# A change to a kernel

A Trainium2 kernel in raw Bass for eight cores. Each change is traced through the code before it is run; then its result is given, and at the end why.

## The inputs

From the reference program:

~~~python
kernel_name = 'mk_cond_resid_d2_seqx_r8_51d876'
~~~

The reference program's inputs, by name, type and shape, before any split over the cores:

~~~text
x: float32 [8, 128, 256]
cond_2048: float32 [8, 256]
L0_cond_Wq: float32 [128, 128]
L0_cond_Wo: float32 [128, 128]
L1_cond_ada_w: float32 [256, 1536]
L1_cond_ada_b: float32 [1536]
L1_cond_qkv_w: float32 [256, 6144]
L1_cond_qkv_b: float32 [6144]
L1_cond_out_w: float32 [2048, 256]
L1_cond_out_b: float32 [256]
L1_cond_ffn_w1: float32 [256, 1024]
L1_cond_ffn_b1: float32 [1024]
L1_cond_ffn_w2: float32 [1024, 256]
L1_cond_ffn_b2: float32 [256]
~~~

## The kernel

This version passes the check below. Parts that the changes do not touch are left out, as marked.

~~~python
from contextlib import ExitStack
import concourse.bass as bass
from concourse import mybir
F32 = mybir.dt.float32
F32R = mybir.dt.float32r
ALU = mybir.AluOpType
ACT = mybir.ActivationFunctionType
AX = mybir.AxisListType
P = 128
CORES = 8
T = 256
D = 128
NH0, DK = 8, 16
NH1, DH = 16, 128
DIM, INNER, MLP = T, NH1 * DH, 4 * T
KT = DIM // P
# ... lines 17 to 26 stand in the diff
MB = MLP // P
RAW = 4
AT = 4
# ... lines 30 to 56 stand in the diff
            return ctx.enter_context(nc.sbuf_tensor(name, shape, dt))
        semaphores = {}
        def s(name):
# ... lines 60 to 72 stand in the diff
        mod_b = sb("mod_b", [P, 8])
        gate_bc = sb("gate_bc", [P, 2, DIM])
        gate_bias = sb("gate_bias", [P, 2, DIM])
        minus_half = sb("minus_half", [P, 1])
        stats = sb("stats", [P, 2, 6])
# ... lines 78 to 108 stand in the diff
        raw = sb("raw", [P, RAW, 2 * HPG * DH])
        wv_h = sb("wv_h", [P, GROUPS, KT, HPG * DH], F32R)
        wv_l = sb("wv_l", [P, GROUPS, KT, HPG * DH], F32R)
        wo_h = sb("wo_h", [P, GROUPS, HPG, DIM], F32R)
        wo_l = sb("wo_l", [P, GROUPS, HPG, DIM], F32R)
        x1_h = sb("x1_h", [P, KT, D], F32R)
        x1_l = sb("x1_l", [P, KT, D], F32R)
        qk = sb("qk", [P, 2, 4, D])
        v_sb = sb("v_sb", [P, 2, HPG * DH])
        nmax1 = sb("nmax1", [P, 2, 2])
        nmax1_s = sb("nmax1_s", [P, 2, 2])
        sum1 = sb("sum1", [P, 2, 2])
        inv1 = sb("inv1", [P, 2, 2])
        x2 = sb("x2", [P, DIM])
# ... lines 123 to 148 stand in the diff
        bank_t, bank_o = (banks[5], banks[0]), banks[7]
        bank_a = [banks[6]] * (PAIRS - 2) + [banks[1], banks[2]]
        bank_x2 = banks[3:5]
        bank_h = [banks[i] for i in (0, 1, 2, 5)]
        bank_f = banks[6]
# ... lines 154 to 162 left out
        def ln_rstd(pool, l):
            pool.wait_ge(s(f"ln_moments{l}"), 1)
            pool.tensor_scalar(var_eps[:, l:l + 1], moments[:, l, 1:2], LN_EPS, None, ALU.add).then_inc(s(f"ln_eps{l}"), 1)
# ... lines 166 to 168 left out
        def ln_normal(dve, l, src):
            dve.wait_ge(s(f"ln_rstd{l}"), 1)
            dve.tensor_scalar(xn[:, :], src[:, :], moments[:, l, 0:1], rstd[:, l:l + 1],
                              ALU.subtract, ALU.mult).then_inc(s(f"ln_normal{l}"), 1)
        def ln_turn(pe, l, bank):
            pe.wait_ge(s(f"ln_normal{l}"), 1)
            for k in range(KT):
                pe.transpose(bank[k][:, 0:P], xn[:, k * P:(k + 1) * P], ident[:, :]).then_inc(s(f"ln_turned{l}"), 1)
        def ln_modulate_act(act, l, bank, dst):
            act.wait_ge(s("modulation"), l + 1)
            act.wait_ge(s(f"ln_turned{l}"), 1)
            act.activation(dst[:, 0, :], bank[0][:, 0:P], ACT.Identity, bias=mod[:, 4 * l:4 * l + 1],
                           scale=mod[:, 4 * l + 2:4 * l + 3]).then_inc(s(f"ln_modulated{l}"), 1)
        def ln_modulate_dve(dve, l, bank, dst):
            dve.wait_ge(s("modulation"), l + 1)
            dve.wait_ge(s(f"ln_turned{l}"), 2)
            dve.tensor_scalar(dst[:, 1, :], bank[1][:, 0:P], mod[:, 4 * l + 3:4 * l + 4], mod[:, 4 * l + 1:4 * l + 2],
                              ALU.mult, ALU.add).then_inc(s(f"ln_modulated{l}"), 1)
# ... lines 187 to 192 left out
        def _(sp):
            def load_qk(p):
                sp.dma_start(wqk[:, p, :, :, :].rearrange("p k w n -> p (k w n)"), w_qk[p])\
                  .then_inc(s(f"ld_qk{p}"), 16)
            def load_chunk(i):
                if i >= RAW:
# ... lines 199 to 208 stand in the diff
            sp.dma_start(w_o[:, :, :, :], wo_t).then_inc(s("ld_w_o"), 16)
            load_qk(0)
            load_chunk(1)
            sp.dma_start(rows_bc[:, :], rows.partition_broadcast(P)).then_inc(s("ld_rows"), 16)
            load_qk(1)
# ... lines 214 to 217 left out
            for p in range(3, PAIRS):
# ... lines 219 to 221 left out
                if p == W2_AFTER:
                    sp.wait_ge(s("weighed"), 2)
                    sp.dma_start(w2.rearrange("p m n -> p (m n)"), w_2).then_inc(s("ld_w2"), 16)
            sp.dma_start(w1.rearrange("p k n -> p (k n)"), w_1).then_inc(s("ld_w1"), 16)
            sp.wait_ge(s("result"), 1)
            sp.dma_start(out, result[:, :]).then_inc(s("stored"), 16)
# ... lines 228 to 246 stand in the diff
            for l in range(2):
                last = pool.tensor_scalar(mod_b[:, 4 * l:4 * l + 4], tab[:, ADA_B + 6 * l:ADA_B + 6 * l + 4], 1.0, 0.0,
                                          ALU.mult, ALU.add)
            last.then_inc(s("mod_b_copied"), 1)
# ... lines 251 to 265 stand in the diff
                hi, lo = (t[:, g, :, :].rearrange("p a n -> p (a n)") for t in (hi, lo))
                pool.wait_ge(s(f"ld_chunk{i}"), 16)
                if what == "o":
                    whole = raw[:, i % RAW, :].rearrange("p (j n) -> p j n", j=HPG)
                    pool.tensor_tensor(whole, whole, gate_bc[:, 0, :].unsqueeze(1).to_broadcast([P, HPG, DIM]), ALU.mult)\
                        .then_inc(s("weights_gated"), 1)
                    pool.wait_ge(s("weights_gated"), g + 1)
                pool.tensor_scalar(hi, raw[:, i % RAW, :], 1.0, 0.0, ALU.mult, ALU.add).then_inc(s("weights_high"), 1)
                pool.wait_ge(s("weights_high"), i + 1)
                pool.tensor_tensor(lo, raw[:, i % RAW, :], hi.bitcast(F32), ALU.subtract)\
# ... lines 276 to 279 left out
            pool.wait_ge(s("gates_read"), 1)
            pool.wait_ge(s("ld_rows"), 16)
            pool.tensor_tensor(gate_bc[:, :, :].rearrange("p g n -> p (g n)"), gate_bc[:, :, :].rearrange("p g n -> p (g n)"),
                               rows_bc[:, GATE_ROWS:GATE_ROWS + 2 * DIM], ALU.add).then_inc(s("gates"), 1)
            pool.wait_ge(s("gates"), 1)
            for i in range(3, len(CHUNKS)):
                split(i)
            for i in range(SPLIT_MB // 2):
# ... lines 288 to 291 left out
                pool.tensor_scalar(w2_h[:, two, :], w2[:, two, :], 1.0, 0.0, ALU.mult, ALU.add).then_inc(s("w2_high"), 1)
                pool.wait_ge(s("w2_high"), i + 1)
                pool.tensor_tensor(w2_l[:, two, :], w2[:, two, :], w2_h[:, two, :].bitcast(F32), ALU.subtract)\
                    .then_inc(s("w2_split"), 1)
            ln_rstd(pool, 1)
            pool.wait_ge(s("x_base"), 1)
            pool.tensor_tensor(x_base[:, :], x_base[:, :], x2[:, :], ALU.add).then_inc(s("x_base"), 1)
        @blk.tensor
        def _(pe):
# ... lines 301 to 352 stand in the diff
                    for k in range(KT):
                        mm = pe.matmul(bank_mod[l][:, i:i + 1], ada[:, k, col * P:(col + 1) * P], temb[:, k:k + 1],
                                       start=(k == 0), stop=(k == KT - 1))
                mm.then_inc(s("modulation_products"), 1)
            def gates(k):
                if k == 0:
                    pe.wait_ge(s("temb_wide"), 1)
                pe.matmul(bank_gates[:, :].rearrange("p (g n) -> p g n", g=2), temb_wide[:, k, :],
                          ada[:, k, :].rearrange("p (h g n) -> p h g n", h=2, g=3)[:, :, 2, :],
                          start=(k == 0), stop=(k == KT - 1)).then_inc(s("gate_products"), 1)
            def weigh(bank, a, k, columns):
                for half in range(2):
                    for j in range(4):
                        h = 4 * a + j
                        mm = pe.matmul(bank[32 * j:32 * j + 32, 0:P], columns(k, h, half),
# ... lines 368 to 385 stand in the diff
            def project(a):
# ... lines 387 to 443 stand in the diff
                    pe.wait_ge(s("qk_biased"), p - 1)
                for w in range(4):
                    for k in range(KT):
                        mm = pe.matmul(bank_qk[p % 2][:, w * D:(w + 1) * D], wqk[:, p, k, w, :], x1[:, k, :],
                                       start=(k == 0), stop=(k == KT - 1))
                mm.then_inc(s("qk_products"), 1)
            def project_v(g):
# ... lines 451 to 456 stand in the diff
                    mm = three(pe, bank_v[:, :], x1_h[:, k, :], x1_l[:, k, :], wv_h[:, g, k, :], wv_l[:, g, k, :],
                               k == 0, k == KT - 1)
                mm.then_inc(s("v_products"), 1)
            def scores(p):
                if p >= 2:
                    pe.wait_ge(s("exps1"), p - 1)
                pe.wait_ge(s("qk_biased"), p + 1)
                for a in range(2):
                    mm = pe.matmul(bank_s[p % 2][:, a * D:(a + 1) * D], qk[:, p % 2, 2 * a, :], qk[:, p % 2, 2 * a + 1, :],
                                   start=True, stop=True)
                mm.then_inc(s("scores"), 1)
            def turn(p):
                pe.wait_ge(s("probs"), p + 1)
                if 1 <= p < PAIRS - 1:
                    pe.wait_ge(s("probs_t"), p)
                for a in range(2):
                    mm = pe.transpose(bank_t[p // (PAIRS - 1)][:, a * D:(a + 1) * D], prob[:, p % 2, a, :], ident[:, :])
                mm.then_inc(s("probs_turned"), 1)
# ... lines 475 to 483 stand in the diff
                    mm = pe.matmul(bank_a[p][:, a * D:(a + 1) * D], v_sb[:, (p // 2) % 2, j * DH:(j + 1) * DH],
                                   prob_t[:, p % 2, a * D:(a + 1) * D], start=True, stop=True)
                mm.then_inc(s("attended"), 1)
            def out_project(p):
                pe.wait_ge(s("attention_low"), p + 1)
                if p % 2 == 0:
                    pe.wait_ge(s("weights_split"), chunk_no("o", p // 2) + 1)
                for a in range(2):
                    j = 2 * (p % 2) + a
                    if p < PAIRS - 1:
                        mm = three(pe, bank_o[:, 0:DIM], at_h[:, p % AT, a, :], at_l[:, p % AT, a, :],
                                   wo_h[:, p // 2, j, :], wo_l[:, p // 2, j, :], p == 0 and a == 0, False)
                    else:
                        mm = pe.matmul(bank_o[:, 0:DIM], at_last[:, a, :], last_w_o[:, j, :], start=False, stop=(a == 1))
                mm.then_inc(s("out_products"), 1)
            pe.wait_ge(s("ln_modulated0"), KT)
# ... lines 500 to 504 left out
            for p in range(PAIRS - 2):
# ... lines 506 to 513 left out
            turn(PAIRS - 2)
            out_project(PAIRS - 5)
            attend(PAIRS - 2)
            out_project(PAIRS - 4)
            turn(PAIRS - 1)
            out_project(PAIRS - 3)
            attend(PAIRS - 1)
# ... lines 521 to 529 stand in the diff
                    pe.wait_ge(s("ld_w1"), 16)
                if m >= len(bank_h):
                    pe.wait_ge(s("hidden"), m - len(bank_h) + 1)
                for k in range(KT):
                    mm = pe.matmul(bank_h[m % len(bank_h)][:, 0:D], w1[:, k, m * P:(m + 1) * P], x2_t[:, k, :],
                                   start=(k == 0), stop=(k == KT - 1))
                mm.then_inc(s("hidden_products"), 1)
            def ffn_out(m):
                start, stop = m == 0, m == MB - 1
                if m < SPLIT_MB:
                    pe.wait_ge(s("w2_split"), m // 2 + 1)
                    pe.wait_ge(s("hidden_low"), m + 1)
                    three(pe, bank_f[:, 0:DIM], hidden_h[:, m, :], hidden_l[:, m, :], w2_h[:, m, :], w2_l[:, m, :],
                          start, stop)
                else:
                    pe.wait_ge(s("w2_gated"), m // 2 + 1)
                    pe.wait_ge(s("hidden"), m + 1)
                    mm = pe.matmul(bank_f[:, 0:DIM], hidden[:, m, :], w2[:, m, :], start=start, stop=stop)
                if m == MB - 1:
                    mm.then_inc(s("ffn_products"), 1)
            for m in range(3):
                ffn_in(m)
            for m in range(MB):
                if m + 3 < MB:
                    ffn_in(m + 3)
# ... lines 555 to 574 stand in the diff
                act.wait_ge(s("value_columns_zeroed"), 1)
                v = bank_values[:, 0:2 * P].rearrange("p (k h e) -> p k h e", k=2, h=NH0)
                for half in range(2):
                    for k in range(2):
                        last = act.activation(v_cols[:, k, :, half, 16 * half:16 * half + 16], v[:, k, :, :], ACT.Copy)
                last.then_inc(s("value_columns"), 1)
# ... lines 581 to 592 stand in the diff
                    act.wait_ge(s("out_products"), p - AT + 1)
                for a in range(2):
                    h = 2 * p + a
                    last = act.activation(at_h[:, p % AT, a, :], bank_a[p][:, a * D:(a + 1) * D], ACT.Identity,
                                          bias=qkv_b[:, 2 * NH1 + h:2 * NH1 + h + 1], scale=1.0)
                last.then_inc(s("attention_high"), 1)
            def softmax_exp(p):
# ... lines 600 to 603 left out
                for a in range(2):
                    last = act.activation(prob[:, p % 2, a, :], bank_s[p % 2][:, a * D:(a + 1) * D], ACT.Exp,
                                          bias=nmax1_s[:, p % 2, a:a + 1], scale=SCALE1, accum_out=sum1[:, p % 2, a:a + 1])
                last.then_inc(s("exps1"), 1)
            def values_out(g):
# ... lines 609 to 611 left out
                act.activation(v_sb[:, g % 2, :], bank_v[:, :], ACT.Copy).then_inc(s("v_read"), 1)
            def probs_out(p):
# ... lines 614 to 616 left out
                act.activation(prob_t[:, p % 2, :], bank_t[p // (PAIRS - 1)][:, 0:2 * D], ACT.Copy).then_inc(s("probs_t"), 1)
# ... lines 618 to 620 left out
            for p in range(PAIRS - 2):
# ... lines 622 to 625 left out
                if p == PAIRS - 3:
                    probs_out(PAIRS - 2)
                softmax_exp(p + 2)
            attention_high(PAIRS - 2)
            probs_out(PAIRS - 1)
            act.activation(warm[:, 1:2], nmax1_s[:, 0, 0:1], ACT.Gelu)
            ln_modulate_act(act, 1, bank_x2, x2_t)
            for m in range(MB):
                act.wait_ge(s("hidden_products"), m + 1)
                act.activation(hidden[:, m, :], bank_h[m % len(bank_h)][:, 0:D], ACT.Gelu,
# ... lines 636 to 679 stand in the diff
                dve.reciprocal(inv_sum0[:, a, :], bank_sums[a][:, 0:P]).then_inc(s("inverse_sums"), 1)
                dve.wait_ge(s("inverse_sums"), a + 1)
                dve.wait_ge(s("weighed"), a + 1)
                dve.tensor_tensor(context0[:, a, :], bank_context[a][:, 0:P], inv_sum0[:, a, :], ALU.mult)\
                   .then_inc(s("normalised"), 1)
            def modulation(l):
                dve.wait_ge(s("modulation_products"), l + 1)
                if l == 0:
# ... lines 688 to 712 stand in the diff
            dve.tensor_tensor(xm[:, :], bank_out0[:, 0:T], x_in[:, :], ALU.add).then_inc(s("layer0_out"), 1)
            ln_moments(dve, 0, xm, s("layer0_out"))
            ln_normal(dve, 0, xm)
            modulation(0)
            ln_modulate_dve(dve, 0, bank_x1, x1)
            dve.wait_ge(s("x1_high"), 1)
            dve.tensor_tensor(x1_l[:, :, :], x1[:, :, :], x1_h[:, :, :].bitcast(F32), ALU.subtract)\
               .then_inc(s("x1_low"), 1)
            def qk_biased(p):
# ... lines 722 to 724 left out
                bias = qkv_b[:, 0:2 * NH1].rearrange("p (w h) -> p h w", w=2)[:, 2 * p:2 * p + 2, :]
                dve.tensor_tensor(qk[:, p % 2, :, :].rearrange("p (a w) n -> p a w n", a=2),
                                  bank_qk[p % 2][:, :].rearrange("p (a w n) -> p a w n", a=2, w=2),
                                  bias.unsqueeze(3).to_broadcast([P, 2, 2, D]), ALU.add).then_inc(s("qk_biased"), 1)
            def softmax_max(p):
                dve.wait_ge(s("scores"), p + 1)
                dve.tensor_reduce(nmax1[:, p % 2, :], bank_s[p % 2][:, 0:2 * D].rearrange("p (a t) -> p a t", a=2),
                                  AX.X, ALU.max, negate=True).then_inc(s("row_max1"), 1)
# ... lines 733 to 735 left out
                dve.tensor_scalar(nmax1_s[:, p % 2, :], nmax1[:, p % 2, :], SCALE1, None, ALU.mult)\
                   .then_inc(s("row_max_scaled1"), 1)
            def softmax_divide(p):
# ... lines 739 to 741 left out
                dve.tensor_tensor(prob[:, p % 2, :, :], prob[:, p % 2, :, :],
                                  inv1[:, p % 2, :].unsqueeze(2).to_broadcast([P, 2, D]), ALU.mult)\
                   .then_inc(s("probs"), 1)
            def attention_low(p):
                dve.wait_ge(s("attention_high"), p + 1)
                for a in range(2):
                    h = 2 * p + a
                    last = dve.scalar_tensor_tensor(out=at_l[:, p % AT, a, :], in0=bank_a[p][:, a * D:(a + 1) * D],
                                                    scalar=qkv_b[:, 2 * NH1 + h:2 * NH1 + h + 1],
                                                    in1=at_h[:, p % AT, a, :].bitcast(F32), op0=ALU.add, op1=ALU.subtract)
                last.then_inc(s("attention_low"), 1)
            def attention_whole(p):
                dve.wait_ge(s("attended"), p + 1)
                dve.tensor_tensor(at_last[:, :, :], bank_a[p][:, 0:2 * D].rearrange("p (a n) -> p a n", a=2),
                                  qkv_b[:, 2 * NH1 + 2 * p:2 * NH1 + 2 * p + 2].unsqueeze(2).to_broadcast([P, 2, D]),
                                  ALU.add).then_inc(s("attention_low"), 1)
# ... lines 758 to 764 left out
            def gate_biases():
                dve.wait_ge(s("gates"), 1)
                dve.tensor_tensor(gate_bias[:, :, :], gate_bc[:, :, :],
                                  rows_bc[:, OUT_B_ROW:].rearrange("p (g n) -> p g n", g=2), ALU.mult)\
                   .then_inc(s("gate_bias"), 1)
            def gate_w2(i):
# ... lines 771 to 773 left out
                dve.tensor_tensor(w2[:, two, :], w2[:, two, :], gate_bc[:, 1, :].unsqueeze(1).to_broadcast([P, 2, DIM]),
                                  ALU.mult).then_inc(s("w2_gated"), 1)
            def residuals():
                dve.wait_ge(s("gate_bias"), 1)
                dve.tensor_tensor(x_gate[:, :], xm[:, :], gate_bias[:, 0, :], ALU.add).then_inc(s("x_gate"), 1)
                dve.tensor_tensor(x_base[:, :], xm[:, :], gate_bias[:, 1, :], ALU.add).then_inc(s("x_base"), 1)
            for p in range(PAIRS - 2):
# ... lines 781 to 784 left out
                elif p <= MB // 2:
# ... lines 786 to 791 left out
            attention_low(PAIRS - 2)
            attention_whole(PAIRS - 1)
            dve.wait_ge(s("out_products"), PAIRS)
            dve.wait_ge(s("x_gate"), 1)
            dve.tensor_tensor(x2[:, :], bank_o[:, 0:DIM], x_gate[:, :], ALU.add).then_inc(s("attention_out"), 1)
# ... lines 797 to 799 left out
            ln_modulate_dve(dve, 1, bank_x2, x2_t)
            for m in range(SPLIT_MB):
                dve.wait_ge(s("hidden"), m + 1)
                dve.tensor_copy(hidden_h[:, m, :], hidden[:, m, :]).then_inc(s("hidden_high"), 1)
                dve.wait_ge(s("hidden_high"), m + 1)
                dve.tensor_tensor(hidden_l[:, m, :], hidden[:, m, :], hidden_h[:, m, :].bitcast(F32), ALU.subtract)\
                   .then_inc(s("hidden_low"), 1)
            dve.wait_ge(s("ffn_products"), 1)
            dve.wait_ge(s("x_base"), 2)
            dve.tensor_tensor(result[:, :], bank_f[:, 0:DIM], x_base[:, :], ALU.add).then_inc(s("result"), 1)
def lay_out(inputs):
    import numpy as np
    c = np.ascontiguousarray
# ... lines 813 to 820 stand in the diff
    qkv = i["L1_cond_qkv_w"].reshape(KT, P, 3, NH1, DH)
    w_qk = qkv[:, :, 0:2].reshape(KT, P, 2, PAIRS, 2, DH).transpose(3, 1, 0, 4, 2, 5).reshape(PAIRS, P, KT * 4 * DH)
# ... lines 823 to 829 stand in the diff
        "w_2": c(i["L1_cond_ffn_w2"].reshape(MB, P, DIM).transpose(1, 0, 2).reshape(P, MB * DIM)),
        "rows": np.concatenate([i["L1_cond_ada_b"][2 * DIM:3 * DIM], i["L1_cond_ada_b"][5 * DIM:6 * DIM],
                                i["L1_cond_out_b"], i["L1_cond_ffn_b2"]]),
# ... lines 833 to 842 stand in the diff
    import concourse.bacc as bacc
    from concourse.bass_utils import run_bass_kernel_spmd
    nc = bacc.Bacc("TRN2", target_bir_lowering=False, num_devices=CORES)
    cores = lay_out(inputs)
    aps = {n: nc.dram_tensor(n + "_dram", a.shape, mybir.dt.from_np(a.dtype), kind="ExternalInput").ap()
           for n, a in cores[0].items()}
    aps["out"] = nc.dram_tensor("out_dram", (D, DIM), F32, kind="ExternalOutput").ap()
    build_program(nc, **aps)
    result = run_bass_kernel_spmd(nc, [{n + "_dram": a for n, a in core.items()} for core in cores],
                                  core_ids=list(range(CORES)))
    return np.stack([result.results[b]["out_dram"] for b in range(CORES)])
~~~

## The check

Each version is built for the chip and then run in the instruction-level simulator with its race detector on. The run must end, and the outputs must be finite and agree with the reference within bounds. A version can fail by a data race, a semaphore race, a deadlock, NaN or inf, wrong values, a read of memory that it has not written, or a refusal by the build. The simulator fills memory that was never written with NaN and refuses most reads of bytes that still belong to an earlier tile.

## Change 1, to the kernel above

~~~diff
--- before.py
+++ after.py
@@ -17,10 +17,11 @@
 NEG = 1e30
 LN_EPS = 1e-6
 SCALE1 = float(DH) ** -0.5
-HEAD_ROWS = 64
-MASK_ROW = 3 * DK
-MAX_ROW = MASK_ROW + 3
-HEAD_PAIRS = NH0 // 2
+HEAD_ROWS = 32
+MASK_ROW = DK
+MAX_ROW = DK + 1
+TILES = 2
+TILE_HEADS = NH0 // TILES
 PAIRS = NH1 // 2
 HPG = 4
 GROUPS = NH1 // HPG
@@ -30,27 +31,22 @@
 W2_AFTER = 3
 V_STEPS = (0, 3, 5)
 SPLIT_MB = MB - 2
-BUSY = (8, 2, 2, 1, 1, 3, 1, 4, 3)
-ROLES, TEMB, ADA_B, QKV_B, B1 = 0, 7, 9, 21, 69
-TABLE = 77
+BUSY = (10, 2, 2, 4, 3)
+X_IN, MASK, W_REP = 0, T, 2 * T
+FRONT = 2 * T + TILES * P
+ROLES, TEMB, ADA_B, QKV_B, B1, W_Q = 0, 2, 4, 16, 64, 72
+TABLE = 72 + P
 GATE_ROWS, OUT_B_ROW, B2_ROW = 0, 2 * DIM, 3 * DIM
 def row_roles():
     import numpy as np
-    t = np.zeros((P, 7), np.float32)
-    t[1, 4] = -1.0
-    for i in range(2):
-        o = i * HEAD_ROWS
-        t[o:o + 3 * DK, 2] = DK ** -0.5
-        t[o + DK:o + 2 * DK, 1] = -1.0
-        t[o + 2 * DK:o + 3 * DK, 0] = -1.0
-        t[o + MASK_ROW:o + MASK_ROW + 3, 2] = NEG
-        t[o + MASK_ROW:o + MASK_ROW + 3, 3] = -NEG
-        t[o + MASK_ROW + 1, 1] = -1.0
-        t[o + MASK_ROW + 2, 0] = -1.0
-        t[o + MAX_ROW:o + MAX_ROW + 2, 3] = 1.0
-    t[:, 5:7] = t[:, 1:2] * t[:, 2:4]
+    t = np.zeros((P, 2), np.float32)
+    for j in range(TILE_HEADS):
+        o = j * HEAD_ROWS
+        t[o:o + DK, 0] = DK ** -0.5
+        t[o + MASK_ROW] = NEG, -NEG
+        t[o + MAX_ROW, 1] = 1.0
     return t
-def build_program(nc, x, cond, table, rows, wq_rep, wq_t, wo_t, ada_w, w_qk, w_v, w_out, w_1, w_2, out):
+def build_program(nc, front, table, rows, wo_t, ada_w, w_qk, w_v, w_out, w_1, w_2, out):
     ctx = ExitStack()
     with ctx:
         def sb(name, shape, dt=F32):
@@ -60,13 +56,16 @@
             if name not in semaphores:
                 semaphores[name] = ctx.enter_context(nc.semaphore("s_" + name))
             return semaphores[name]
+        head = sb("head", [P, FRONT])
+        x_in, mask_bc = head[:, X_IN:X_IN + T], head[:, MASK:MASK + T]
+        w_rep = head[:, W_REP:].rearrange("p (g n) -> p g n", g=TILES)
         tab = sb("tab", [P, TABLE])
         rows_bc = sb("rows_bc", [P, 4 * DIM])
-        role = tab[:, ROLES:ROLES + 7]
+        role = tab[:, ROLES:ROLES + 2]
         temb = tab[:, TEMB:TEMB + KT]
         qkv_b = tab[:, QKV_B:QKV_B + 3 * NH1]
+        w_q = tab[:, W_Q:W_Q + P]
         ident = sb("ident", [P, P])
-        x_in = sb("x_in", [P, T])
         ada = sb("ada", [P, KT, 6 * DIM])
         temb_wide = sb("temb_wide", [P, KT, P])
         mod = sb("mod", [P, 8])
@@ -78,31 +77,20 @@
         moments = sb("moments", [P, 2, 2])
         var_eps = sb("var_eps", [P, 2])
         rstd = sb("rstd", [P, 2])
-        mask_bc = sb("mask_bc", [P, T])
         x_masked = sb("x_masked", [P, T])
-        mask_high = sb("mask_high", [2, T], F32R)
-        mask_parts = sb("mask_parts", [2, T], F32R)
-        mask_rows = sb("mask_rows", [2, P], F32R)
-        w_rep = sb("w_rep", [P, HEAD_PAIRS, P])
-        w_q = sb("w_q", [P, P])
+        mask_row = sb("mask_row", [1, P])
         w_o = sb("w_o", [P, 2, 2, P])
         ones_c = sb("ones_c", [P, 2, 32])
-        minus_low = sb("minus_low", [2, 1])
         ones = nc.const_aps.tensor(1.0, [P, P], F32)
-        zh = sb("zh", [P, HEAD_PAIRS, T], F32R)
-        zr = sb("zr", [P, HEAD_PAIRS, T])
-        zrh = sb("zrh", [P, HEAD_PAIRS, T], F32R)
-        left = sb("left", [P, HEAD_PAIRS, T], F32R)
-        left_max = sb("left_max", [P, HEAD_PAIRS, T], F32R)
-        right = sb("right", [P, HEAD_PAIRS, T], F32R)
-        nmax = sb("nmax", [P, NH0, 2])
-        max_cols = sb("max_cols", [P, HEAD_PAIRS, 2, P])
+        left = sb("left", [P, TILES, T])
+        right = sb("right", [P, TILES, T])
+        left_max = sb("left_max", [P, TILES, T])
+        max_cols = sb("max_cols", [P, TILES, 2, P])
         v_cols = sb("v_cols", [P, 2, NH0, 2, 32])
         inv_sum0 = sb("inv_sum0", [P, 2, P])
         context0 = sb("context0", [P, 2, P])
         xm = sb("xm", [P, DIM])
         exp0 = sb("exp0", [P, NH0, 2, T])
-        z = exp0[:, 0:2, :, :].rearrange("p h k t -> p (h k) t")
         w1 = exp0[:, 0:4, :, :].rearrange("p h k t -> p (h k t)").rearrange("p (k n) -> p k n", k=KT)
         w2 = exp0[:, 4:8, :, :].rearrange("p h k t -> p (h k t)").rearrange("p (m n) -> p m n", m=MB)
         wqk = sb("wqk", [P, PAIRS, KT, 4, DH])
@@ -123,26 +111,25 @@
         warm = sb("warm", [P, 2])
         w2_h, w2_l = (t[:, 0:2, :, :].rearrange("p g k n -> p (g k n)").rearrange("p (m n) -> p m n", m=MB)
                       for t in (wv_h, wv_l))
-        xn = v_cols[:, 0, 0:4, :, :].rearrange("p h a e -> p (h a e)")
-        x1 = v_cols[:, 1, 0:4, :, :].rearrange("p h a e -> p (h a e)").rearrange("p (k n) -> p k n", k=KT)
-        x2_t = x_masked[:, :].rearrange("p (k n) -> p k n", k=KT)
-        result = inv_sum0[:, :, :].rearrange("p a n -> p (a n)")
-        prob = max_cols[:, 0:2, :, :]
-        prob_t = max_cols[:, 2:4, :, :].rearrange("p a g n -> p a (g n)")
-        at_h = left_max[:, :, :].rearrange("p a (j n) -> p a j n", j=2)
-        at_l = zh[:, :, :].rearrange("p a (j n) -> p a j n", j=2)
-        at_last = w_o[:, 0, :, :]
-        x_gate = w_rep[:, 0:2, :].rearrange("p g n -> p (g n)")
-        x_base = w_rep[:, 2:4, :].rearrange("p g n -> p (g n)")
-        hidden_h, hidden_l = (t[:, :, :].rearrange("p g (a n) -> p (g a) n", a=2) for t in (zrh, right))
-        hidden = zr[:, :, :].rearrange("p g (a n) -> p (g a) n", a=2)
+        xn = sb("xn", [P, DIM])
+        x1 = sb("x1", [P, KT, D])
+        x2_t = sb("x2_t", [P, KT, D])
+        result = sb("result", [P, DIM])
+        prob = sb("prob", [P, 2, 2, D])
+        prob_t = sb("prob_t", [P, 2, 2 * D])
+        at_h = sb("at_h", [P, AT, 2, D], F32R)
+        at_l = sb("at_l", [P, AT, 2, D], F32R)
+        at_last = sb("at_last", [P, 2, D])
+        x_gate = sb("x_gate", [P, DIM])
+        x_base = sb("x_base", [P, DIM])
+        hidden = sb("hidden", [P, MB, D])
+        hidden_h, hidden_l = (t[:, 2, :, :].rearrange("p k n -> p (k n)").rearrange("p (m n) -> p m n", m=MB)
+                              for t in (wv_h, wv_l))
         banks = [ctx.enter_context(nc.psum_tensor(f"bank{i}", [P, 512], F32)) for i in range(8)]
-        bank_z = (banks[0], banks[1], banks[6], banks[7])
-        bank_q, bank_k = banks[2:6], banks[0:2]
-        bank_values, bank_gates, bank_m = banks[6], banks[6], banks[7]
-        bank_mod, bank_spare = (banks[7], banks[0]), banks[6][:, 3 * P:]
-        bank_sums, bank_context, bank_out0 = (banks[6], banks[3]), (banks[2], banks[4]), banks[5]
-        bank_x1 = banks[2:4]
+        bank_z, bank_values, bank_warm = banks[4:6], banks[6], banks[7]
+        bank_sums, bank_context, bank_out0 = (banks[0], banks[4]), (banks[1], banks[5]), banks[6]
+        bank_gates, bank_mod = banks[2], (banks[3], banks[0])
+        bank_x1 = banks[4:6]
         bank_qk = banks[0:2]
         bank_v = banks[2]
         bank_s = banks[3:5]
@@ -199,10 +186,7 @@
                     sp.wait_ge(s("weights_split"), i - RAW + 1)
                 what, g = CHUNKS[i]
                 sp.dma_start(raw[:, i % RAW, :], (w_v if what == "v" else w_out)[g]).then_inc(s(f"ld_chunk{i}"), 16)
-            sp.dma_start(x_in[:, :], x).then_inc(s("ld_x"), 16)
-            for n in range(2):
-                sp.dma_start(w_rep[:, 2 * n:2 * n + 2, :], wq_rep[n]).then_inc(s(f"ld_w_rep{n}"), 16)
-            sp.dma_start(w_q[:, :], wq_t).then_inc(s("ld_w_q"), 16)
+            sp.dma_start(head[:, :], front).then_inc(s("ld_front"), 16)
             for k in range(KT):
                 sp.dma_start(ada[:, k, :], ada_w[k]).then_inc(s("ld_ada"), 16)
             load_chunk(0)
@@ -228,19 +212,17 @@
             sp.wait_ge(s("stored"), 16)
         @blk.gpsimd
         def _(pool):
-            pool.memset(mask_rows[:, :].bitcast(F32), 0.0).then_inc(s("zeroed"), 1)
+            pool.memset(mask_row[:, :], 0.0).then_inc(s("zeroed"), 1)
             pool.memset(ident[:, :], 0.0).then_inc(s("zeroed"), 1)
             pool.memset(ones_c[:, :, :], 0.0).then_inc(s("zeroed"), 1)
-            pool.memset(minus_low[:, :], -1.0).then_inc(s("zeroed"), 1)
-            pool.memset(max_cols[:, :, :, :], 0.0).then_inc(s("max_columns_zeroed"), 1)
-            pool.wait_ge(s("zeroed"), 4)
-            pool.memset(minus_low[0:1, :], 0.0).then_inc(s("constants"), 1)
-            pool.memset(mask_rows[:, :].bitcast(F32).rearrange("p (i r) -> p i r", i=2)[:, :, MASK_ROW:MASK_ROW + 3], 1.0)\
+            pool.wait_ge(s("zeroed"), 3)
+            pool.memset(mask_row[:, :].rearrange("p (j r) -> p j r", j=TILE_HEADS)[:, :, MASK_ROW:MASK_ROW + 1], 1.0)\
                 .then_inc(s("constants"), 1)
             pool.affine_select(out=ident[:, :], in_=ident[:, :], compare_op=ALU.not_equal, fill=1.0, base=0,
                                pattern=[[-1, P]], channel_multiplier=1).then_inc(s("constants"), 1)
             for a in range(2):
                 pool.memset(ones_c[:, a, 16 * a:16 * a + 16], 1.0).then_inc(s("constants"), 1)
+            pool.memset(max_cols[:, :, :, :], 0.0).then_inc(s("max_columns_zeroed"), 1)
             pool.memset(v_cols[:, :, :, :, :], 0.0).then_inc(s("value_columns_zeroed"), 1)
             pool.memset(minus_half[:, :], -0.5).then_inc(s("exponent"), 1)
             pool.wait_ge(s("ld_table"), 16)
@@ -251,15 +233,6 @@
             pool.wait_ge(s("mod_b_copied"), 1)
             scales = mod_b[:, :].rearrange("p (l i) -> p l i", l=2)[:, :, 2:4]
             pool.tensor_scalar(scales, scales, 1.0, None, ALU.add).then_inc(s("mod_b"), 1)
-            for g in range(HEAD_PAIRS):
-                pool.wait_ge(s("queries_read"), g + 1)
-                pool.tensor_scalar(zr[:, g, :], z[:, g, :], role[:, 2:3], role[:, 3:4], ALU.mult, ALU.add)\
-                    .then_inc(s("right_scaled"), 1)
-                if g >= 2:
-                    pool.wait_ge(s("right_scaled"), g + 1)
-                    pool.wait_ge(s("right_high"), g + 1)
-                    pool.tensor_tensor(right[:, g, :], zr[:, g, :], zrh[:, g, :].bitcast(F32), ALU.add)\
-                        .then_inc(s("right_last"), 1)
             def split(i):
                 what, g = CHUNKS[i]
                 hi, lo = (wv_h, wv_l) if what == "v" else (wo_h, wo_l)
@@ -301,52 +274,49 @@
             def keep_busy(n, bank):
                 for _ in range(n):
                     pe.matmul(bank[:, 0:P], ones, ones, start=True, stop=True)
+            def mask_rows(g):
+                if g == 0:
+                    pe.wait_ge(s("constants"), 4)
+                    pe.wait_ge(s("ld_front"), 16)
+                pe.matmul(bank_z[g][:, 0:T], mask_row[:, :], mask_bc[0:1, :], start=True, stop=False)
             def queries(g):
                 if g == 0:
                     pe.wait_ge(s("masked_x"), 1)
-                if g % 2 == 0:
-                    pe.wait_ge(s(f"ld_w_rep{g // 2}"), 16)
-                pe.matmul(bank_z[g][:, 0:T], w_rep[:, g, :], x_masked[:, :], start=True, stop=False)
-                if g == 0:
-                    pe.wait_ge(s("constants"), 5)
-                    pe.wait_ge(s("mask_parts"), 1)
-                pe.matmul(bank_z[g][:, 0:T], mask_rows[:, :], mask_parts[:, :], start=False, stop=True)\
+                pe.matmul(bank_z[g][:, 0:T], w_rep[:, g, :], x_masked[:, :], start=False, stop=True)\
                   .then_inc(s("queries"), 1)
-            def scores_qk(h):
-                if h % 2 == 0:
-                    pe.wait_ge(s("left"), h // 2 + 1)
-                    pe.wait_ge(s("right" if h < 4 else "right_last"), h // 2 % 2 + 1)
-                if h >= len(bank_q):
-                    pe.wait_ge(s("row_max"), h - len(bank_q) + 1)
-                g, o = h // 2, HEAD_ROWS * (h % 2)
-                for k in range(2):
-                    mm = pe.matmul(bank_q[h % 4][:, k * T:(k + 1) * T], left[o:o + MAX_ROW, g, k * P:(k + 1) * P],
-                                   right[o:o + MAX_ROW, g, :], start=True, stop=True)
-                mm.then_inc(s("scores_q"), 1)
-            def scores_kq(h):
-                if h % 2 == 0:
-                    pe.wait_ge(s("left_with_max"), 1 + h // 2)
-                if h >= 2:
-                    pe.wait_ge(s("exps"), h - 1)
-                g, o = h // 2, HEAD_ROWS * (h % 2)
-                for k in range(2):
-                    mm = pe.matmul(bank_k[h % 2][:, k * T:(k + 1) * T],
-                                   right[o:o + MAX_ROW + 2, g, k * P:(k + 1) * P],
-                                   left_max[o:o + MAX_ROW + 2, g, :], start=True, stop=True)
-                mm.then_inc(s("scores_k"), 1)
-            def max_rows(g):
-                pe.wait_ge(s("max_columns"), g + 1)
-                if g:
-                    pe.wait_ge(s("left_with_max"), g)
-                for k in range(2):
-                    mm = pe.transpose(bank_m[:, k * P:(k + 1) * P], max_cols[:, g, k, :], ident[:, :])
-                mm.then_inc(s("max_rows"), 1)
             def values():
-                pe.wait_ge(s("ld_w_q"), 16)
+                pe.wait_ge(s("ld_table"), 16)
                 for k in range(2):
                     mm = pe.matmul(bank_values[:, k * P:(k + 1) * P], x_in[:, k * P:(k + 1) * P], w_q[:, :],
                                    start=True, stop=True)
                 mm.then_inc(s("values"), 1)
+            def scores_qk(g):
+                pe.wait_ge(s("right"), g + 1)
+                for k in range(2):
+                    for j in range(TILE_HEADS):
+                        o = HEAD_ROWS * j
+                        if g == 1 and k == 0 and j == 2:
+                            pe.wait_ge(s("value_columns"), 1)
+                        mm = pe.matmul(banks[TILE_HEADS * g + j][:, k * T:(k + 1) * T],
+                                       left[o:o + MAX_ROW, g, k * P:(k + 1) * P], right[o:o + MAX_ROW, g, :],
+                                       start=True, stop=True)
+                        if k == 1:
+                            mm.then_inc(s("scores_q"), 1)
+            def max_rows(g):
+                pe.wait_ge(s("row_max"), TILE_HEADS * (g + 1))
+                for k in range(2):
+                    mm = pe.transpose(banks[TILE_HEADS * g][:, k * P:(k + 1) * P], max_cols[:, g, k, :], ident[:, :])
+                mm.then_inc(s("max_rows"), 1)
+            def scores_kq(g):
+                pe.wait_ge(s("left_with_max"), g + 1)
+                for k in range(2):
+                    for j in range(TILE_HEADS):
+                        o = HEAD_ROWS * j
+                        mm = pe.matmul(banks[TILE_HEADS * g + j][:, k * T:(k + 1) * T],
+                                       right[o:o + MAX_ROW + 1, g, k * P:(k + 1) * P],
+                                       left_max[o:o + MAX_ROW + 1, g, :], start=True, stop=True)
+                        if k == 1:
+                            mm.then_inc(s("scores_k"), 1)
             def modulation(l):
                 for i in range(4):
                     col = 6 * l + i
@@ -368,18 +338,12 @@
                                        exp0[:, h, k, half * P:(half + 1) * P],
                                        start=(k == 0 and half == 0), stop=(k == 1 and half == 1))
                 return mm
-            def sums(a, k):
-                if k == 0:
-                    pe.wait_ge(s("exps"), 4 * a + 4)
-                    if a == 0:
-                        pe.wait_ge(s("value_columns"), 1)
-                    else:
-                        pe.wait_ge(s("row_max"), NH0)
-                mm = weigh(bank_sums[a], a, k, lambda k, h, half: ones_c[:, half, :])
-                if k == 1:
-                    mm.then_inc(s("summed"), 1)
+            def sums(a):
+                pe.wait_ge(s("exps"), TILE_HEADS * (a + 1))
+                for k in range(2):
+                    mm = weigh(bank_sums[a], a, k, lambda k, h, half: ones_c[:, half, :])
+                mm.then_inc(s("summed"), 1)
             def context(a):
-                pe.wait_ge(s("row_max"), NH0)
                 for k in range(2):
                     mm = weigh(bank_context[a], a, k, lambda k, h, half: v_cols[:, k, h, half, :])
                 mm.then_inc(s("weighed"), 1)
@@ -387,57 +351,37 @@
                 pe.wait_ge(s("normalised"), a + 1)
                 if a == 0:
                     pe.wait_ge(s("ld_w_o"), 16)
-                    pe.wait_ge(s("row_max"), NH0)
                 for half in range(2):
                     mm = pe.matmul(bank_out0[:, half * P:(half + 1) * P], w_o[:, a, half, :], context0[:, a, :],
                                    start=(a == 0 and half == 0), stop=(a == 1 and half == 1))
                 mm.then_inc(s("projected"), 1)
-            keep_busy(BUSY[0], bank_m)
-            for g in range(3):
+            keep_busy(BUSY[0], bank_warm)
+            for g in range(TILES):
+                mask_rows(g)
+            for g in range(TILES):
                 queries(g)
+            values()
             scores_qk(0)
             scores_qk(1)
-            queries(3)
-            scores_qk(2)
-            scores_qk(3)
-            pe.wait_ge(s("queries_high"), HEAD_PAIRS)
-            keep_busy(BUSY[1], bank_m)
-            values()
-            keep_busy(BUSY[2], bank_k[0])
+            pe.wait_ge(s("row_max"), 1)
+            keep_busy(BUSY[1], banks[0])
             max_rows(0)
-            keep_busy(BUSY[3], bank_k[0])
-            scores_qk(4)
-            scores_qk(5)
-            scores_qk(6)
-            keep_busy(BUSY[4], bank_k[0])
-            scores_qk(7)
+            pe.wait_ge(s("row_max"), 2)
+            keep_busy(BUSY[2], banks[1])
             scores_kq(0)
+            max_rows(1)
             scores_kq(1)
-            max_rows(1)
-            pe.wait_ge(s("value_columns"), 1)
-            keep_busy(BUSY[5], bank_spare)
-            scores_kq(2)
-            scores_kq(3)
-            max_rows(2)
-            keep_busy(BUSY[6], bank_spare)
-            sums(0, 0)
-            scores_kq(4)
-            scores_kq(5)
-            max_rows(3)
-            sums(0, 1)
-            scores_kq(6)
-            scores_kq(7)
+            sums(0)
             context(0)
-            sums(1, 0)
-            sums(1, 1)
+            pe.wait_ge(s("ld_ada"), 16 * KT)
+            for k in range(KT):
+                gates(k)
+            sums(1)
             context(1)
             project(0)
             project(1)
-            pe.wait_ge(s("ld_ada"), 16 * KT)
-            gates(0)
             modulation(0)
             ln_turn(pe, 0, bank_x1)
-            gates(1)
             def project_qk(p):
                 pe.wait_ge(s(f"ld_qk{p}"), 16)
                 if p >= 2:
@@ -451,6 +395,7 @@
                 pe.wait_ge(s("weights_split"), chunk_no("v", g) + 1)
                 if g == 0:
                     pe.wait_ge(s("x1_low"), 1)
+                    pe.wait_ge(s("gates_read"), 1)
                 else:
                     pe.wait_ge(s("v_read"), g)
                 for k in range(KT):
@@ -475,9 +420,7 @@
             def attend(p):
                 pe.wait_ge(s("probs_t"), p + 1)
                 pe.wait_ge(s("v_read"), p // 2 + 1)
-                if p == 0:
-                    pe.wait_ge(s("gates_read"), 1)
-                elif p < PAIRS - 2:
+                if 0 < p < PAIRS - 2:
                     pe.wait_ge(s("attention_low"), p)
                 for a in range(2):
                     j = 2 * (p % 2) + a
@@ -521,9 +464,9 @@
             out_project(PAIRS - 2)
             out_project(PAIRS - 1)
             modulation(1)
-            keep_busy(BUSY[7], bank_h[1])
+            keep_busy(BUSY[3], bank_h[1])
             ln_turn(pe, 1, bank_x2)
-            keep_busy(BUSY[8], bank_h[1])
+            keep_busy(BUSY[4], bank_h[1])
             def ffn_in(m):
                 if m == 0:
                     pe.wait_ge(s("ln_modulated1"), KT)
@@ -555,20 +498,14 @@
                 ffn_out(m)
         @blk.scalar
         def _(act):
-            act.dma_start(mask_bc[:, :], cond.partition_broadcast(P)).then_inc(s("ld_mask"), 16)
             act.dma_start(tab[:, :], table).then_inc(s("ld_table"), 16)
             act.activation(warm[:, 0:1], ones[:, 0:1], ACT.Exp)
-            act.wait_ge(s("ld_table"), 16)
-            for g in range(HEAD_PAIRS):
+            for g in range(TILES):
                 act.wait_ge(s("queries"), g + 1)
-                act.activation(z[:, g, :], bank_z[g][:, 0:T], ACT.Copy).then_inc(s("queries_read"), 1)
-                act.activation(zh[:, g, :], bank_z[g][:, 0:T], ACT.Copy).then_inc(s("queries_high"), 1)
-                act.wait_ge(s("queries_read"), g + 1)
-                act.activation(zrh[:, g, :], z[:, g, :], ACT.Identity,
-                               bias=role[:, 6:7], scale=role[:, 5:6]).then_inc(s("right_high"), 1)
+                act.activation(left[:, g, :], bank_z[g][:, 0:T], ACT.Copy).then_inc(s("left"), 1)
             def exponentials(h):
                 act.wait_ge(s("scores_k"), h + 1)
-                act.activation(exp0[:, h, :, :].rearrange("p k t -> p (k t)"), bank_k[h % 2][:, :], ACT.Exp)\
+                act.activation(exp0[:, h, :, :].rearrange("p k t -> p (k t)"), banks[h][:, :], ACT.Exp)\
                    .then_inc(s("exps"), 1)
             def value_columns():
                 act.wait_ge(s("values"), 1)
@@ -581,12 +518,12 @@
             value_columns()
             for h in range(NH0):
                 exponentials(h)
+            act.wait_ge(s("gate_products"), KT)
+            act.activation(gate_bc[:, :, :].rearrange("p g n -> p (g n)"), bank_gates[:, :], ACT.Copy)\
+               .then_inc(s("gates_read"), 1)
             ln_modulate_act(act, 0, bank_x1, x1)
             act.wait_ge(s("ln_modulated0"), KT)
             act.activation(x1_h[:, :, :], x1[:, :, :], ACT.Copy).then_inc(s("x1_high"), 1)
-            act.wait_ge(s("gate_products"), KT)
-            act.activation(gate_bc[:, :, :].rearrange("p g n -> p (g n)"), bank_gates[:, :], ACT.Copy)\
-               .then_inc(s("gates_read"), 1)
             def attention_high(p):
                 act.wait_ge(s("attended"), p + 1)
                 if p >= AT:
@@ -636,44 +573,25 @@
                                bias=tab[:, B1 + m:B1 + m + 1], scale=1.0).then_inc(s("hidden"), 1)
         @blk.vector
         def _(dve):
-            dve.wait_ge(s("ld_mask"), 16)
-            dve.wait_ge(s("ld_x"), 16)
+            dve.wait_ge(s("ld_front"), 16)
             dve.tensor_tensor(x_masked[:, :], x_in[:, :], mask_bc[:, :], ALU.mult).then_inc(s("masked_x"), 1)
-            dve.tensor_copy(mask_high[:, :], mask_bc[0:2, :]).then_inc(s("mask_high"), 1)
-            dve.wait_ge(s("constants"), 1)
-            dve.wait_ge(s("mask_high"), 1)
-            dve.scalar_tensor_tensor(out=mask_parts[:, :], in0=mask_high[:, :].bitcast(F32), scalar=minus_low[:, :],
-                                     in1=mask_bc[0:2, :], op0=ALU.mult, op1=ALU.add).then_inc(s("mask_parts"), 1)
-            dve.wait_ge(s("ld_table"), 16)
-            dve.tensor_copy(temb_wide[:, :, :], temb[:, :].unsqueeze(2).to_broadcast([P, KT, P])).then_inc(s("temb_wide"), 1)
-            def left_operand(g):
-                dve.wait_ge(s("queries_high"), g + 1)
-                dve.scalar_tensor_tensor(out=left[:, g, :], in0=zh[:, g, :].bitcast(F32), scalar=role[:, 0:1],
-                                         in1=z[:, g, :], op0=ALU.mult, op1=ALU.add).then_inc(s("left"), 1)
             def right_operand(g):
-                dve.wait_ge(s("right_scaled"), g + 1)
-                dve.wait_ge(s("right_high"), g + 1)
-                dve.tensor_tensor(right[:, g, :], zr[:, g, :], zrh[:, g, :].bitcast(F32), ALU.add)\
+                if g == 0:
+                    dve.wait_ge(s("ld_table"), 16)
+                dve.wait_ge(s("left"), g + 1)
+                dve.tensor_scalar(right[:, g, :], left[:, g, :], role[:, 0:1], role[:, 1:2], ALU.mult, ALU.add)\
                    .then_inc(s("right"), 1)
             def row_max(h):
+                g, j = divmod(h, TILE_HEADS)
+                if h == 0:
+                    dve.wait_ge(s("max_columns_zeroed"), 1)
                 dve.wait_ge(s("scores_q"), h + 1)
-                dve.tensor_reduce(nmax[:, h, :], bank_q[h % 4][:, :].rearrange("p (k t) -> p k t", k=2),
-                                  AX.X, ALU.max, negate=True).then_inc(s("row_max"), 1)
-            def max_high(g):
-                if g == 0:
-                    dve.wait_ge(s("max_columns_zeroed"), 1)
-                dve.wait_ge(s("row_max"), 2 * g + 2)
-                dve.tensor_copy(max_columns(g)[:, :, :, MAX_ROW].bitcast(F32R), nmax[:, 2 * g:2 * g + 2, :])\
-                   .then_inc(s("max_high"), 1)
-            def max_low(g):
-                dve.wait_ge(s("max_high"), g + 1)
-                dve.tensor_tensor(max_columns(g)[:, :, :, MAX_ROW + 1], nmax[:, 2 * g:2 * g + 2, :],
-                                  max_columns(g)[:, :, :, MAX_ROW], ALU.subtract).then_inc(s("max_columns"), 1)
-            def max_columns(g):
-                return max_cols[:, g, :, :].rearrange("p k (i r) -> p i k r", i=2)
+                dve.tensor_reduce(max_cols[:, g, :, HEAD_ROWS * j + MAX_ROW],
+                                  banks[h][:, :].rearrange("p (k t) -> p k t", k=2), AX.X, ALU.max, negate=True)\
+                   .then_inc(s("row_max"), 1)
             def left_with_max(g):
                 dve.wait_ge(s("max_rows"), g + 1)
-                dve.tensor_tensor(left_max[:, g, :], bank_m[:, 0:T], left[:, g, :].bitcast(F32), ALU.add)\
+                dve.tensor_tensor(left_max[:, g, :], banks[TILE_HEADS * g][:, 0:T], left[:, g, :], ALU.add)\
                    .then_inc(s("left_with_max"), 1)
             def divide(a):
                 dve.wait_ge(s("summed"), a + 1)
@@ -688,25 +606,15 @@
                     dve.wait_ge(s("mod_b"), 1)
                 dve.tensor_tensor(mod[:, 4 * l:4 * l + 4], bank_mod[l][:, 0:4], mod_b[:, 4 * l:4 * l + 4], ALU.add)\
                    .then_inc(s("modulation"), 1)
-            left_operand(0)
-            right_operand(0)
-            left_operand(1)
-            row_max(0)
-            right_operand(1)
-            row_max(1)
-            for g in range(HEAD_PAIRS - 1):
-                max_high(g)
-                if g == 0:
-                    left_operand(2)
-                row_max(2 * g + 2)
-                max_low(g)
-                if g == 0:
-                    left_operand(3)
-                row_max(2 * g + 3)
-                left_with_max(g)
-            max_high(HEAD_PAIRS - 1)
-            max_low(HEAD_PAIRS - 1)
-            left_with_max(HEAD_PAIRS - 1)
+            for g in range(TILES):
+                right_operand(g)
+            for h in range(TILE_HEADS + 1):
+                row_max(h)
+            left_with_max(0)
+            for h in range(TILE_HEADS + 1, NH0):
+                row_max(h)
+            left_with_max(1)
+            dve.tensor_copy(temb_wide[:, :, :], temb[:, :].unsqueeze(2).to_broadcast([P, KT, P])).then_inc(s("temb_wide"), 1)
             divide(0)
             divide(1)
             dve.wait_ge(s("projected"), 2)
@@ -813,8 +721,7 @@
     i = {k: np.asarray(v) for k, v in inputs.items()}
     wq_t = i["L0_cond_Wq"].T
     rep = np.zeros((P, NH0, HEAD_ROWS), np.float32)
-    for n in range(3):
-        rep[:, :, n * DK:(n + 1) * DK] = wq_t.reshape(P, NH0, DK)
+    rep[:, :, 0:DK] = wq_t.reshape(P, NH0, DK)
     wo_t = np.zeros((4, 2, DK, 2, 2, D), np.float32)
     for half in range(2):
         wo_t[:, half, :, :, half, :] = i["L0_cond_Wo"].T.reshape(2, 4, DK, D).transpose(1, 2, 0, 3)
@@ -823,7 +730,7 @@
     w_v = qkv[:, :, 2].reshape(KT, P, GROUPS, HPG * DH).transpose(2, 1, 0, 3).reshape(GROUPS, P, KT * HPG * DH)
     w_out = i["L1_cond_out_w"].reshape(GROUPS, HPG, DH, DIM).transpose(0, 2, 1, 3).reshape(GROUPS, P, HPG * DIM)
     shared = {
-        "wq_rep": c(rep.reshape(P, 2, HEAD_PAIRS // 2, P).transpose(1, 0, 2, 3)), "wq_t": c(wq_t), "wo_t": wo_t.reshape(P, 2, 2, D),
+        "wo_t": wo_t.reshape(P, 2, 2, D),
         "ada_w": i["L1_cond_ada_w"].reshape(KT, P, 6 * DIM),
         "w_qk": c(w_qk), "w_v": c(w_v), "w_out": c(w_out),
         "w_1": c(i["L1_cond_ffn_w1"].reshape(KT, P, MLP).transpose(1, 0, 2).reshape(P, KT * MLP)),
@@ -833,10 +740,11 @@
     }
     cores = []
     for b in range(CORES):
+        front = np.concatenate([i["x"][b], np.broadcast_to(i["cond_2048"][b], (P, T)), rep.reshape(P, TILES * P)], axis=1)
         table = np.concatenate([
             row_roles(), i["cond_2048"][b].reshape(KT, P).T, i["L1_cond_ada_b"].reshape(12, P).T,
-            i["L1_cond_qkv_b"].reshape(3 * NH1, DH).T, i["L1_cond_ffn_b1"].reshape(MB, P).T], axis=1)
-        cores.append({"x": i["x"][b], "cond": i["cond_2048"][b], "table": c(table), **shared})
+            i["L1_cond_qkv_b"].reshape(3 * NH1, DH).T, i["L1_cond_ffn_b1"].reshape(MB, P).T, wq_t], axis=1)
+        cores.append({"front": c(front), "table": c(table), **shared})
     return cores
 def kernel(**inputs):
     import numpy as np
~~~

### Trace

1. The hunks, in order.
 - Constants: HEAD_ROWS 32, MASK_ROW 16, MAX_ROW 17, TILES 2, TILE_HEADS 4; BUSY has five entries; TABLE is 200 columns, FRONT 768.
 - `row_roles` becomes [P, 2].
 - Buffers: `head` holds x, mask and `w_rep`; `w_q` moves into `tab`; `left`, `right`, `left_max` become fp32 [P, 2, 256]; z/zh/zr/zrh, `nmax` and the mask parts go; twelve late aliases become tensors; `hidden_h/l` alias `wv_h/l[:, 2]`.
 - Banks: z 4,5; values 6; warm 7; sums 0,4; context 1,5; out0 6; gates 2; mod 3,0; x1 4,5.
 - SP: one `ld_front`. Pool: `constants` totals 4, right-operand loop removed.
 - PE: `mask_rows`, tiled scores, `max_rows` in banks 0 and 4, gates moved earlier; `project_v(0)` waits for `gates_read`.
 - ACT: `left` copies, exponentials of `banks[h]`, gates before x1.
 - DVE: new right/max/left order, `temb_wide` later. Host: `front`, `table`.

2. Space, bytes per partition. head 3072, tab 800, rows_bc 4096, ident 512, ada 12288, temb_wide 1024, gate_bc and gate_bias 4096, small ones about 200: 26.1 K. x_masked 1024, mask_row 512, w_o 2048, ones_c 256, left/right/left_max 6144, max_cols 2048, v_cols 4096, inv_sum0/context0/xm 3072, exp0 16384: about 61.7 K. wqk 32768, raw 16384, four split weights 65536, x1_h/l 2048, qk and v_sb 8192, x2 1024 and scalars: about 187.7 K. New: xn, x1, x2_t, result 4096; prob and prob_t 4096; at_h/l 8192; at_last, x_gate, x_base 3072; hidden 4096: 23552. Total is about 211.2 K against about 212,800. Removed against added: 35908 bytes of old front buffers plus the 308-byte old table go; 3072 + 800 + 512 + 6144 + 2048 + 23552 = 36128 come. That is 88 bytes less than the version that was built, so it fits.

3. Host shapes. `rep.reshape(P, 256)` plus 256 + 256 gives 768 = FRONT. Table columns: 2+2+12+48+8 = 72, then `wq_t` 128, so W_Q = 72 is right. Head h = 4g+j sits at columns 32j of tile g.

4. Arithmetic. Row o+16 of z comes from `mask_row` (ones at 16, 48, 80, 112) times the mask; w_rep is zero there. `right` is `left*role0 + role1`: rows 0..15 q/4, row 16 m·1e30−1e30, row 17 1. `scores_qk` contracts 17 rows. The old roles had the same product split in high and low parts. `negate=True` puts −max in column 32j+17; the transpose brings it to row 17; `left[17]` is 0, so `left_max[17]` = −max, multiplied by right's 1. Question: can the max fail to cancel? Both contractions sum the same rows 0..16 first and the max last if accumulation is sequential in fp32; then the largest entry cancels exactly. The Trainium skill gives fp32 accumulation but not the inner order of an fp32 matmul, so a residue leading to inf or wrong weights remains a possibility.

5. Start of PE. `mask_rows(0)` waits `constants` 4: mask_row ones, ident, two ones_c increments make 4; the earlier memsets make `zeroed` 3. It also waits `ld_front`, covering `mask_bc[0:1]`, later `w_rep` and `x_in`. Groups in banks 4 and 5 start with `start=True` and finish in `queries` with `start=False`; each bank has one open group. Written M is 128, so every row of `left` is defined.

6. `scores_qk(0)`: `right` ≥ 1, operands at partitions 0, 32, 64, 96, all legal row tiles; the four tiles go to banks 0..3. Row tiles sharing one bank would collide, but each j has its own bank. `scores_q` rises at k=1 for j=0..3. `scores_qk(1)`: `right` ≥ 2 implies both ACT reads of banks 4 and 5; at j=2 it waits for `value_columns`, so ACT has read bank 6. Bank 7 was only PE's.

7. Max phase. DVE does row_max 0..4, `left_with_max(0)`, 5..7, `left_with_max(1)`. `row_max` 1 precedes busy matmuls in bank 0; `max_rows(0)` waits 4. Could `row_max(4)` block? It needs `scores_q` 5, which PE issued before; its block on `value_columns` needs only ACT, values and Pool's memset. Busy matmuls in bank 1 follow `row_max` 2. `scores_kq(0)` needs `left_with_max` 1, so bank 0's maxima are read; banks 1..3 were released by the count of 4. `max_rows(1)` needs 8 and uses bank 4, then `scores_kq(1)` needs `left_with_max` 2. No cycle. `max_cols` was zeroed before `row_max(0)` by `max_columns_zeroed`; reduce output [P, 2] matches.

8. Exponentials. ACT reads bank h at `scores_k` h+1, raised after that bank's second half; PE is then in other banks. `sums(0)` waits `exps` 4 and takes bank 0, `context(0)` then takes bank 1; gates take bank 2 after the same wait, with `temb_wide` issued after `left_with_max(1)`, which does not depend on gates. `sums(1)` waits `exps` 8 before banks 4, 5; `project` uses bank 6, already read. `modulation(0)` uses bank 3, released by `exps` 4. ACT's gates read comes after all exps, which PE has already fed. The removed `value_columns` wait before context is covered by step 6.

9. Into layer 1. `ln_turn` writes banks 4, 5 after `normalised` 2 through project and xm. `project_v(0)` overwrites bank 2 only after `gates_read`. `project_qk` banks 0, 1 were read by `divide(0)`. `scores(0)` bank 3 follows DVE's modulation read through `ln_modulated0`; `attend` bank 6 follows `layer0_out`. Dropping the `gates_read` wait in `attend(0)` is harmless since gates left bank 6.

10. Removed ACT wait on `ld_table`. ACT first uses `tab` in `attention_high`, after DVE's `ld_table` wait through right, scores and later counts. Pool's mod_b and PE's values have their own waits.

11. `hidden_h = wv_h[:, 2]`: 2×512 = 8×128 elements. Last reader is `project_v(2)`, whose products pass through `v_read` and attention before any hidden value. `w2_h` uses groups 0:2, disjoint. exp0's w1 and w2 loads follow SP's `weighed` 2, after PE's in-order sums. Full waits in some left-out loops cannot be checked; no printed line there uses a removed name.

12. Weighing: no certain fault. The riskiest new access is `scores_kq`/`max_rows` reusing banks 0 and 4, closed by `row_max` counts and `left_with_max`. The remaining doubt is the cancellation in step 4 at 1e30. A pass is forecast.

Verdict before the run: it passes the check (chance of passing: 77 in 100).

### Result

The version passed the check. It also gave the right result on a Trainium2 chip.

## Why change 1 passed

A near version failed with a data race:

~~~text
PsumBankConflict: PSUM bank conflict (core 0): Activation READ(bank4) and the earlier DVE READ(bank4) both use PSUM bank 4, partitions 0-31, and nothing orders them: the earlier instruction is DVE instruction #2 and engine Activation is only synchronized with DVE instructions through #1.
[cut]
~~~

From that version to this one:

~~~diff
--- before.py
+++ after.py
@@ -292,5 +292,4 @@
                 mm.then_inc(s("values"), 1)
             def scores_qk(g):
-                pe.wait_ge(s("left"), g + 1)
                 pe.wait_ge(s("right"), g + 1)
                 for k in range(2):
@@ -580,6 +579,6 @@
                 if g == 0:
                     dve.wait_ge(s("ld_table"), 16)
-                dve.wait_ge(s("queries"), g + 1)
-                dve.tensor_scalar(right[:, g, :], bank_z[g][:, 0:T], role[:, 0:1], role[:, 1:2], ALU.mult, ALU.add)\
+                dve.wait_ge(s("left"), g + 1)
+                dve.tensor_scalar(right[:, g, :], left[:, g, :], role[:, 0:1], role[:, 1:2], ALU.mult, ALU.add)\
                    .then_inc(s("right"), 1)
             def row_max(h):
@@ -593,5 +592,4 @@
             def left_with_max(g):
                 dve.wait_ge(s("max_rows"), g + 1)
-                dve.wait_ge(s("left"), g + 1)
                 dve.tensor_tensor(left_max[:, g, :], banks[TILE_HEADS * g][:, 0:T], left[:, g, :], ALU.add)\
                    .then_inc(s("left_with_max"), 1)
~~~

The place that could most easily break is the first use of `bank_z[g]`, bank 4 for g = 0. ACT copies it with `act.activation(left[:, g, :], bank_z[g][:, 0:T], ACT.Copy)`. In the near version DVE read the same bank for `right`, and of PE's counts both engines waited only on `queries`. Nothing ordered the two reads, which is what the message reports: Activation READ and DVE READ on bank 4. The part of it that is printed names no source line. DVE #2 is likely `right` for g = 0, and #1 `masked_x`, which ACT knows through `queries`.

The deciding rule is in the message and in the Trainium skill's PSUM page: two engines must not access one bank and quadrant together, and two reads count.

Here `dve.wait_ge(s("left"), g + 1)` precedes a `right` that reads `left` in SBUF, so DVE no longer touches `bank_z` for it. The same edge lets `scores_qk` wait on `right` alone. `right` ≥ 2 implies both ACT copies are done before `scores_qk(1)` writes banks 4 and 5. It also makes the `left` wait in `left_with_max` unnecessary, because DVE has already waited for that count.

The trace in hindsight. Step 6 decided most: `right` ≥ 2 covers both ACT reads of banks 4 and 5. Step 4 records that `right` is computed from `left`, but no step asks whether ACT and DVE could read `bank_z` at the same time, the fault the near version shows. Step 2's recount holds: 35908 + 308 bytes go, 36128 come, 88 fewer. The open doubt in step 4, cancellation of the maximum, is settled for these inputs by the passing check and the right result on the chip. Step 11 names left-out loops as unchecked.

To carry over. When a change lets a second engine use a freshly written PSUM bank, check that two readers released by the same producer's semaphore are ordered with each other, or that the second reads an SBUF copy behind the first one's semaphore.
